# A change to a kernel

A Trainium2 kernel in raw Bass. Each change is traced through the code before it is run; then its result is given, and at the end why.

## The inputs

From the reference program:

~~~python
kernel_name = 'mk_seq_preln_d1_jaxref_r4_f49497'
_drawn_inputs = setup_inputs
def setup_inputs(seed: int=0):
    np.random.seed(seed)
    _w = jnp.asarray
    def _L0_attn_setup():
        import jax, jax.numpy as jnp
        import numpy as np
        D_MODEL = 512
        GN_EPS = 1e-05
        key = jax.random.key(seed)
        ks = jax.random.split(key, 6)
        B, T, D = (4, 512, D_MODEL)
        s = 1.0 / np.sqrt(D)
        return {'x': jax.random.normal(ks[0], (B, T, D), dtype=jnp.float32), 'Wr': jax.random.normal(ks[1], (D, D), dtype=jnp.float32) * s, 'Wk': jax.random.normal(ks[2], (D, D), dtype=jnp.float32) * s, 'Wv': jax.random.normal(ks[3], (D, D), dtype=jnp.float32) * s, 'Wo': jax.random.normal(ks[4], (D, D), dtype=jnp.float32) * s, 'decay': jnp.ones((D,), dtype=jnp.float32) * 0.99, 'gn_weight': jnp.ones((D,), dtype=jnp.float32), 'gn_bias': jnp.zeros((D,), dtype=jnp.float32)}
    _L0_attn_in = _L0_attn_setup()
    def _L0_ffn_setup():
        import jax, jax.numpy as jnp
        import numpy as np
        E = 64
        K = 4
        H = 512
        I = 384
        C = 64
        B, S = (1, 512)
        key = jax.random.key(seed)
        ks = jax.random.split(key, 8)
        sh = 1.0 / np.sqrt(H).astype(np.float32)
        si = 1.0 / np.sqrt(I).astype(np.float32)
        return {'x': jax.random.normal(ks[0], (B, S, H), jnp.float32), 'w_router': jax.random.normal(ks[1], (E, H), jnp.float32) * sh, 'w_gate': jax.random.normal(ks[2], (E, H, I), jnp.float32) * sh, 'w_up': jax.random.normal(ks[3], (E, H, I), jnp.float32) * sh, 'w_down': jax.random.normal(ks[4], (E, I, H), jnp.float32) * si, 'w_sh_gate': jax.random.normal(ks[5], (H, I), jnp.float32) * sh, 'w_sh_up': jax.random.normal(ks[6], (H, I), jnp.float32) * sh, 'w_sh_down': jax.random.normal(ks[7], (I, H), jnp.float32) * si}
    _L0_ffn_in = _L0_ffn_setup()
    _d = {'L0_attn_x': _L0_attn_in['x'], 'L0_attn_Wr': _L0_attn_in['Wr'], 'L0_attn_Wk': _L0_attn_in['Wk'], 'L0_attn_Wv': _L0_attn_in['Wv'], 'L0_attn_Wo': _L0_attn_in['Wo'], 'L0_attn_decay': _L0_attn_in['decay'], 'L0_attn_gn_weight': _L0_attn_in['gn_weight'], 'L0_attn_gn_bias': _L0_attn_in['gn_bias'], 'L0_ffn_w_router': _L0_ffn_in['w_router'], 'L0_ffn_w_gate': _L0_ffn_in['w_gate'], 'L0_ffn_w_up': _L0_ffn_in['w_up'], 'L0_ffn_w_down': _L0_ffn_in['w_down'], 'L0_ffn_w_sh_gate': _L0_ffn_in['w_sh_gate'], 'L0_ffn_w_sh_up': _L0_ffn_in['w_sh_up'], 'L0_ffn_w_sh_down': _L0_ffn_in['w_sh_down']}
    _x0 = _d['L0_attn_x']
    _d['L0_attn_x'] = jax.random.normal(jax.random.fold_in(jax.random.key(seed), 1), (2, 1024, 512), dtype=_x0.dtype)
    del _x0
    return _d
def setup_inputs(seed=0):
    import zlib
    import numpy as np
    out = dict(_drawn_inputs(seed))
    spreads = {'L0_attn_decay': (0.9900000095367432, 0.2),
     'L0_attn_gn_weight': (1.0, 0.2),
     'L0_attn_gn_bias': (0.0, 0.1)}
    factors = {}
    for name, (base, spread) in spreads.items():
        noise = np.random.default_rng([zlib.crc32(name.encode()), seed]).standard_normal(out[name].shape)
        drawn = base * np.exp(spread * noise) if base else spread * noise
        out[name] = jnp.asarray(drawn.astype(out[name].dtype))
    for name, factor in factors.items():
        out[name] = (out[name] * factor).astype(out[name].dtype)
    return out
~~~

## The kernel

This version passes the check below. Parts that the changes do not touch are left out, as marked.

~~~python
from contextlib import ExitStack
import concourse.bass as bass
from concourse import mybir
F32 = mybir.dt.float32
F32R = mybir.dt.float32r
U32 = mybir.dt.uint32
I32 = mybir.dt.int32
BF16 = mybir.dt.bfloat16
ALU = mybir.AluOpType
ACT = mybir.ActivationFunctionType
AX = mybir.AxisListType
P = 128
SEQS, T, D = 2, 1024, 512
TOKENS = SEQS * T
# ... lines 15 to 18 left out
E, TOPK, I, C = 64, 4, 384, 64
IC = I // P
# ... lines 21 to 25 left out
GROUPS = E // 4
# ... lines 27 to 31 left out
LEAD = 3
SHARED = TOKENS // P - LEAD
LATE = TOKENS // P - LEAD
def moe_block(nc, x, wr, wk, wv, wo, decay, gn_w, gn_b, w_router, w_gate, w_up, w_down,
# ... lines 36 to 38 left out
    with ExitStack() as ctx:
# ... lines 40 to 43 left out
        bank = [ctx.enter_context(nc.psum_tensor(f"bank{i}", [P, 512], F32)) for i in range(8)]
        ps_r, ps_k, ps_v, ps_t = bank[0:2], bank[2:4], bank[4:6], bank[6:8]
        ps_y, ps_l, ps_mean = [ps_r[0], ps_v[0], ps_r[1], ps_v[1]], ps_k, ps_k[1]
        ps_g, ps_u, ps_xt, ps_ht, ps_d = bank[0:2], bank[2:4], bank[4], bank[5], bank[6:8]
        ps_tok = ps_ht[:, I:I + P]
# ... lines 49 to 60 left out
        ident = tile("ident", [P, P])
# ... lines 62 to 140 left out
        sg, gu = ([tile(f"{name}{n}", [P, I], at=None if n < 2 else xw_at + i * I * 4) for n in range(3)]
                  for i, name in enumerate(("sg", "gu")))
        guT = [tile(f"guT{n}", [P, IC, P], at=None if n < 2 else st_at + 2048) for n in range(3)]
# ... lines 144 to 160 left out
        def down(r, u, e):
            return slot(r, u)[:, e, 2, :].rearrange("p (c n) -> p c n", c=IC)
        sh_gu = [sh_sb[:, w, :].rearrange("p (c n) -> p c n", c=KC) for w in range(2)]
        sh_dn = sh_sb[:, 2, :].rearrange("p (c n) -> p c n", c=IC)
        def fill_matrix(eng, j, r, u, k):
            for e in range(2):
                src = (w_gate, w_up, w_down)[k][bass.ds(j * 4 + (u * 2 + e), 1)].rearrange("a (p c) n -> (a p) (c n)", p=P)
                for h in range(PIECES):
                    cols = slice(h * W // PIECES, (h + 1) * W // PIECES)
                    eng.dma_start(slot(r, u)[:, e, k, cols], src[:, cols]).then_inc(w_full[(2 * r + u) % SLOTS][k], 16)
        def chunk(ap, c, n=KC):
            return ap.rearrange("p (m c) -> p c m", c=n)[:, c, :]
        def landed(j, thirds, r, u):
            if isinstance(j, int) and j == 0:
                return (1 + u) * ADD
            return (j * 2 + (thirds + (1 - (r == 0) if u == 0 else 2))) * ADD
        def landed_before(j, thirds, r, u):
            return landed(j - 1, thirds - (r == 0), (r + 2) % 3, u)
        def turned_stores(i):
            return 16 * len(range(i, LATE, 4))
        def need(eng, s, v):
            if not isinstance(v, int) or v > 0:
                eng.wait_ge(s, v)
# ... lines 184 to 229 left out
        xg_turned, xT_ready, wcol_ready = sem2("xg_turned"), sem2("xT_ready"), sem2("wcol_ready")
        xS_full = [sem(f"xS_full{r}") for r in range(3)]
        g_ready, u_ready, sg_ready, gu_ready, gu_turned, guT_ready, d_ready = (
            [sem(f"{n}{u}") for u in range(3)]
            for n in ("g_ready", "u_ready", "sg_ready", "gu_ready", "gu_turned", "guT_ready", "d_ready"))
        y_out, ym_ready, yS_ready = sem2("y_out"), sem2("ym_ready"), sem("yS_ready")
        tok_col_ready, tok_row_ready = sem2("tok_col_ready"), sem2("tok_row_ready")
        same_ready, midx_ready, m_ready = sem2("same_ready"), sem2("midx_ready"), sem2("m_ready")
# ... lines 238 to 244 left out
        def xc_place(n):
            i = n % RING if n < TILES else (n - TILES) // 2
            before = 2 if i < 2 else 1
            return x2[n], ring_full[i], 16 * (before + (n // RING if n < TILES else TILES // RING) + 1)
        def turned_after(s):
            return {0: (4,), 1: (5, 6), 2: (7,)}.get(s, ())
        class Steps:
            def __init__(self, eng, s):
                self.eng, self.s, self.base, self.n = eng, s, 0, 0
            def then(self, ins, apart=False):
                self.n += 1
                ins.then_inc(self.s, 1)
# ... lines 257 to 259 left out
            def loop(self, i, per, before):
                self.base, self.n = i * per + before, 0
        block = ctx.enter_context(nc.Block())
        @block.sync
        def _(sp):
# ... lines 265 to 267 left out
            def wait(s, v):
                need(sp, s, v)
                if not isinstance(v, int):
                    sp.nop(nofuse=True)
            def load_matrix(j, r, u, k):
                wait((g_ready, u_ready, d_ready)[k][1 - u], j - 1 + u)
                fill_matrix(sp, j, r, u, k)
            def load_shared_tile(t, r):
                if not isinstance(t, int) or t >= 3:
                    wait(u_ready[2], t + (LEAD - 2))
# ... lines 278 to 330 left out
            def load_even_pair(j, r, matrices=2, shared=True):
                for k in range(matrices):
                    load_matrix(j, r, 0, k)
                    if k == 0 and shared:
                        load_shared_tile(j - 1, (r + 2) % 3)
            def group(j, r, last=False, shared=True):
                for k in range(2):
                    load_matrix(j, r, 1, k)
                if not last:
                    load_even_pair(j + 1, (r + 1) % 3, shared=shared)
            for j in range(1, 3):
                group(j, j, shared=False)
            with sp.Fori(0, (SHARED - 4) // 3) as i:
                for n in range(3):
                    group(i * 3 + (n + 3), n)
            for j in range(SHARED - 1, GROUPS):
                group(j, j % 3, last=j == GROUPS - 1, shared=j < SHARED)
        @block.gpsimd
        def _(pool):
# ... lines 350 to 352 left out
            pool.memset(ident[:, :], 0.0).then_inc(ident_steps, 1)
            pool.wait_ge(ident_steps, 1)
            pool.affine_select(out=ident[:, :], in_=ident[:, :], compare_op=ALU.not_equal, fill=1.0,
# ... lines 356 to 368 left out
            for i in (0, 2):
                for c in range(KC):
                    if c == 0:
                        pool.wait_ge(hi_ready, i + 1)
                    ins = pool.tensor_tensor(w_lo[i][:, c, :], raw[i][:, c, :], w_hi[i][:, c, :].bitcast(F32), ALU.subtract)
                ins.then_inc(lo_ready, 1)
# ... lines 375 to 414 left out
            for s in range(STEPS):
# ... lines 416 to 418 left out
                if s == 1:
# ... lines 420 to 422 left out
                    pool.tensor_copy(ident_half[:, :], ident[:, :])
# ... lines 424 to 457 left out
            def gather(j, r, u):
                need(pool, xg_turned[u], j - 2)
                need(pool, wcol_ready[u], j - 2)
# ... lines 461 to 464 left out
            def add_group(j, thirds, r):
                def add_pair(u, n):
                    pool.wait_ge(midx_ready[u], j + 1)
                    pool.wait_ge(ym_ready[u], j + 1)
                    need(pool, added, n)
# ... lines 470 to 475 left out
                add_pair(0, 0 if isinstance(j, int) and j == 0 else landed_before(j, thirds, r, 1))
                batch = r == 0 and not (isinstance(j, int) and j == 0)
                if batch:
                    tiles = 1 if isinstance(j, int) and j == GROUPS - 1 else 3
                    pool.wait_ge(yS_ready, TOKENS // P if tiles == 1 else j + LEAD)
                    pool.wait_ge(added, landed(j, thirds, r, 0))
# ... lines 482 to 484 left out
                add_pair(1, landed(j, thirds, r, 0) + ADD * batch)
# ... lines 486 to 491 left out
            pool.wait_ge(u_ready[2], LEAD)
# ... lines 493 to 499 left out
            pool.wait_ge(late_stored, 16 * LEAD)
# ... lines 501 to 504 left out
            before = seq.n
            with pool.Fori(0, (GROUPS - 4) // 3) as i:
                seq.loop(i, 6, before)
# ... lines 508 to 511 left out
            seq.base, seq.n = 0, before + 2 * (GROUPS - 4)
            for j in range(GROUPS - 2, GROUPS):
                add_group(j, j // 3, j % 3)
            pool.wait_ge(added, landed(GROUPS - 1, (GROUPS - 1) // 3, (GROUPS - 1) % 3, 1))
        @block.scalar
        def _(act):
# ... lines 518 to 525 left out
            def step(s):
                u = s % 2
                act.wait_ge(r_ready, s + 1)
                need(act, outlo_done, s - 1)
                need(act, stat_done, s - 1)
# ... lines 531 to 536 left out
                need(act, kv_done, s - 1)
# ... lines 538 to 557 left out
            def turned_xw(n):
# ... lines 559 to 562 left out
                last = n - 2
                if 0 <= last < TILES - 2:
                    act.wait_ge(logit_ready, last + 1)
                    act.wait_ge(xwT_stored[last % 4], 16 * (last // 4 + 1))
# ... lines 567 to 576 left out
            def store_late(t):
                act.wait_ge(yS_ready, t + 1)
                act.dma_start(out[(LATE + t) * P:(LATE + t + 1) * P, :], x2[LATE + t][:, :]).then_inc(late_stored, 16)
# ... lines 580 to 605 left out
            turned_x(2)
            turned_x(3)
            high(2)
            act.wait_ge(setup, 3)
            act.wait_ge(const_ready, 1)
            for c in range(KC):
                act.activation(scale[:, c, :], pos_i[:, :], ACT.Exp, scale=dec[:, 3, c:c + 1]).then_inc(setup, 1)
            for c in range(KC):
                act.wait_ge(power_ready, c + 1)
                act.activation(inv[:, c, :], inv[:, c, :], ACT.Exp).then_inc(inv_made, 1)
            for s in range(STEPS):
                step(s)
                if s == 0:
                    output_weights()
                else:
                    out_high(s - 1)
                for n in turned_after(s):
                    turned_x(n)
            out_high(STEPS - 1)
            turned_x(TILES)
            norm_x(TILES + 1, 1)
            for i in range(TILES):
                store_residual(i)
                store_normed(i)
                turned_xw(i)
                store_turned(i)
                if i + 1 < TILES:
                    turned_x(TILES + 1 + i)
                if i + 2 < TILES:
                    norm_x(TILES + 2 + i, 3 + 2 * i)
            for s in range(STEPS, 2 * STEPS):
                step(s)
                if s > STEPS:
                    out_high(s - 1)
                if s == STEPS + 1:
                    exponentials(0)
            out_high(2 * STEPS - 1)
            for n in range(TILES, TILES + 4):
                turned_xw(n)
                store_residual(n)
                store_normed(n)
                store_turned(n)
            for n in range(TILES + 4, 2 * TILES):
                turned_xw(n)
            for n in range(TILES + 4, 2 * TILES):
                store_normed(n)
            exponentials(1)
            for n in range(TILES + 4, LATE):
                store_residual(n)
                store_turned(n)
            def turned_tokens(j, u):
                act.wait_ge(xg_turned[u], j + 1)
                need(act, u_ready[u], j)
                act.activation(xT[u][:, :, :], ps_xt[:, :].rearrange("p (c t) -> p c t", c=KC),
                               ACT.Copy).then_inc(xT_ready[u], 1)
            def silu(j, n, u):
                act.wait_ge(g_ready[n], j + 1)
                need(act, gu_ready[n], j)
                act.activation(sg[n][:, :], ps_g[u][:, 0:I], ACT.Silu).then_inc(sg_ready[n], 1)
# ... lines 665 to 694 stand in the diff
                act.activation(guT[2][:, :, :], ps_xt[:, 0:I].rearrange("p (c t) -> p c t", c=IC),
                               ACT.Copy).then_inc(guT_ready[2], 1)
            silu(0, 2, 1)
            silu(1, 2, 1)
            shared_turn_copy(0)
            shared_turn_copy(1)
            silu(2, 2, 1)
            store_late(0)
            shared_turn_copy(2)
# ... lines 704 to 713 stand in the diff
            for j in range(SHARED - 1, GROUPS):
                group(j, j // 3, j % 3, left=GROUPS - 1 - j)
        @block.vector
        def _(dve):
            seq = Steps(dve, dve_seq)
            norms = [0, 0]
            def give_variance(var):
                dve.tensor_scalar(var_eps[norms[0] % 4][:, :], var, LN_EPS, None, ALU.add).then_inc(var_ready, 1)
                norms[0] += 1
            def take_power():
                norms[1] += 1
                dve.wait_ge(rstd_ready, norms[1])
                return rstd[(norms[1] - 1) % 4]
            def row_stats(src, shifted=False):
                u = norms[0] % 4
                seq.then(dve.bn_stats(stats[:, :], src[:, :]))
                seq.then(dve.bn_aggr(mv[u][:, :], stats[:, :]))
                if shifted:
                    seq.then(dve.tensor_scalar(neg_mean[u][:, :], mv[u][:, 0:1], -1.0, None, ALU.mult))
                give_variance(mv[u][:, 1:2])
            def normalise(src, dst):
                u = norms[1] % 4
                r = take_power()
                return dve.tensor_scalar(dst[:, :], src[:, :], mv[u][:, 0:1], r[:, :], ALU.subtract, ALU.mult)
            def x_stats(n):
                x_tile, full, value = xin_place(n)
                dve.wait_ge(full, value)
                row_stats(x_tile, shifted=n > TILES)
            def x_norm(n):
                need(dve, xn_turned, n - 1)
                normalise(xin_place(n)[0], xn[n % 2]).then_inc(xn_ready, 1)
            def x_low(n):
                bank_n = n % 2 if n < TILES else 1
                i = n % TILES
                dve.wait_ge(xhi_ready, n + 1)
                if n == TILES:
                    dve.wait_ge(k_ready, STEPS)
                for k in range(KC):
                    t = slice(i * P, (i + 1) * P)
                    ins = dve.tensor_tensor(x_lo[k][:, t], ps_t[bank_n][:, k * P:(k + 1) * P],
                                            x_hi[:, k, t].bitcast(F32), ALU.subtract)
                ins.then_inc(xlo_ready, 1)
            def invert(s):
                c, h = s % KC, s // KC
                t = slice(h * HALF, (h + 1) * HALF)
                dve.tensor_scalar(inv[:, c, t], inv[:, c, t], 1e10, None, ALU.min).then_inc(inv_ready, 1)
            def step(s):
                u, c, h = s % 2, s % KC, s % STEPS // KC
                dve.wait_ge(k_ready, s + 1)
                dve.wait_ge(vscaled, s + 1)
                dve.tensor_tensor(kv[:, :], ps_k[u][:, :], v_sb[u][:, :], ALU.mult).then_inc(kv_done, 1)
                dve.wait_ge(kv_done, s + 1)
                seq.then(dve.tensor_tensor_scan(state[u][:, :], ones[:, :].to_broadcast([P, HALF]), kv[:, :],
                                                0.0 if h == 0 else carry[:, c:c + 1], ALU.mult, ALU.add))
                if h == 0:
                    seq.then(dve.tensor_copy(carry[:, c:c + 1], state[u][:, HALF - 1:HALF]))
                dve.wait_ge(rscaled, s + 1)
                dve.tensor_tensor(r_sb[u][:, :], state[u][:, :], r_sb[u][:, :], ALU.mult).then_inc(out_done, 1)
                dve.wait_ge(out_done, s + 1)
# ... lines 773 to 809 left out
            def pick(b, h):
# ... lines 811 to 818 left out
                need(dve, wgt_stored, 16 * b)
# ... lines 820 to 871 left out
            for c in range(KC):
                ins = dve.tensor_tensor(w_lo[1][:, c, :], raw[1][:, c, :], w_hi[1][:, c, :].bitcast(F32), ALU.subtract)
            ins.then_inc(v_lo_ready, 1)
# ... lines 875 to 923 left out
            for s in range(STEPS, 2 * STEPS):
# ... lines 925 to 928 left out
                elif s == STEPS + 1:
                    make_keys(0)
                    best_rounds(0, range(2))
                elif s == STEPS + 2:
                    best_rounds(0, range(2, 5))
                elif s == STEPS + 3:
                    weight_sums(0)
                    best_rounds(0, range(5, 8))
                elif s == STEPS + 5:
                    halves_together()
                    merge_rounds(range(4))
                elif s == STEPS + 6:
# ... lines 941 to 947 left out
            def gated(j, n, u):
                dve.wait_ge(sg_ready[n], j + 1)
                dve.wait_ge(u_ready[n], j + 1)
                need(dve, gu_turned[n], j)
                dve.tensor_tensor(gu[n][:, :], sg[n][:, :], ps_u[u][:, 0:I], ALU.mult).then_inc(gu_ready[n], 1)
            def turn_copy(j, n, src):
                dve.wait_ge(gu_turned[n], j + 1)
                need(dve, d_ready[n], j)
                dve.tensor_copy(guT[n][:, :, :], src[:, 0:I].rearrange("p (c t) -> p c t", c=IC)).then_inc(guT_ready[n], 1)
            residual(TILES)
            for n in range(TILES, 2 * TILES):
                if n + 1 < 2 * TILES:
                    residual(n + 1)
                second_norm(n)
                if n > TILES + 1:
                    take_logits(n - 2)
            pick(1, 0)
            take_logits(2 * TILES - 2)
            take_logits(2 * TILES - 1)
            pick(1, 1)
            make_keys(1)
            best_rounds(1, range(2))
            weight_sums(1)
            gated(0, 2, 1)
            best_rounds(1, range(2, 8))
            gated(1, 2, 1)
            dve.wait_ge(xw_stored[0], 16 * SEQS * TILES // 4)
            dve.wait_ge(best_moved, 2)
            seq.then(dve.tensor_tensor(slots[:, :], best[0:E, :], ps_u[0][0:E, C - 1::-1], ALU.max))
            seq.then(dve.tensor_scalar(bump[:, :], slots[:, :], MEMBER, MEMBER, ALU.is_ge, ALU.mult))
            seq.then(dve.tensor_tensor(slots[:, :], slots[:, :], bump[:, :], ALU.subtract))
            for h in range(2):
                dve.tensor_scalar(tok2[:, h, :], slots[:, :], -1.0, float(TOKENS), ALU.mult, ALU.add).then_inc(tok_ready, 1)
            dve.wait_ge(tok_turned, 1)
            dve.tensor_copy(pair_idx[0:C, :], chunk(ps_g[0][0:C, 0:E], 0, 2)).then_inc(idx_ready, 1)
            dve.tensor_copy(pair_idx[C:P, :], chunk(ps_g[0][C:P, 0:E], 1, 2)).then_inc(idx_ready, 1)
            dve.tensor_copy(pair_tok[0:C, :], chunk(ps_g[0][0:C, 0:E], 0, 2)).then_inc(pair_tok_ready, 1)
            dve.tensor_copy(pair_tok[C:P, :], chunk(ps_g[0][C:P, 0:E], 1, 2)).then_inc(pair_tok_ready, 1)
            dve.memset(twice[:, :], 0.0).then_inc(pair_tok_ready, 1)
            dve.wait_ge(pair_tok_ready, 3)
            def shared_residual(t):
                dve.wait_ge(d_ready[2], t + 1)
                dve.tensor_tensor(x2[LATE + t][:, :], ps_d[1][:, :], x2[LATE + t][:, :], ALU.add).then_inc(yS_ready, 1)
            shared_residual(0)
            gated(2, 2, 1)
            shared_residual(1)
            def merged_out(j, thirds, r, u):
                dve.wait_ge(m_ready[u], j + 1)
                if not isinstance(j, int) or j:
                    dve.wait_ge(added, landed_before(j, thirds, r, u))
                dve.tensor_copy(ym[u][:, :], ps_d[0][:, :]).then_inc(ym_ready[u], 1)
            def same_tokens(j, r, u):
                dve.wait_ge(tok_row_ready[u], j + 1)
                seq.then(dve.tensor_scalar(shared_tok[C:P, :], ps_tok[C:P, 0:C], tok_col[u][C:P, :], None, ALU.is_equal))
                seq.then(dve.tensor_reduce(twice[C:P, :], shared_tok[C:P, :], AX.X, ALU.max))
                dve.scalar_tensor_tensor(out=midx[r][u][:, :], in0=twice[:, :], scalar=float(TOKENS), in1=tok_col[u][:, :],
                                         op0=ALU.mult, op1=ALU.add).then_inc(midx_ready[u], 1)
                dve.wait_ge(wcol_ready[u], j + 1)
# ... lines 1006 to 1033 stand in the diff
            per = (seq.n - before) // 3
            before = seq.n
            with dve.Fori(0, (SHARED - 4) // 3) as i:
                seq.loop(i, 3 * per, before)
                for n in range(3):
                    group(i * 3 + (n + 3), i + 1, n)
            seq.base, seq.n = 0, before + per * (SHARED - 4)
            for j in range(SHARED - 1, GROUPS):
                group(j, j // 3, j % 3, shared=j <= SHARED)
            merged_out(GROUPS - 1, (GROUPS - 1) // 3, (GROUPS - 1) % 3, 1)
        @block.tensor
        def _(pe):
            def turn_x(n):
                pe.wait_ge(xn_ready, n + 1)
                need(pe, xlo_ready, n - 1 if n < TILES else n)
                bank_n = n % 2 if n < TILES else 1
                for c in range(KC):
                    ins = pe.transpose(ps_t[bank_n][:, c * P:(c + 1) * P], chunk(xn[n % 2][:, :], c), ident[:, :])
                ins.then_inc(xn_turned, 1)
            def output_rows():
                pe.wait_ge(vectors_in, 16 * 2)
                pe.wait_ge(raw_in[3], 16)
                for ps, vector in ((ps_v[1], gnw_sb), (ps_k[1], gnb_sb)):
                    for c in range(KC):
                        ins = pe.matmul(ps[:, :], vector[:, c:c + 1].to_broadcast([P, P]), raw[3][:, c, :],
                                        start=(c == 0), stop=(c == KC - 1))
                    ins.then_inc(rows_ready, 1)
            def step(s):
                u, c, h = s % 2, s % KC, s % STEPS // KC
                t = slice(h * HALF, (h + 1) * HALF)
                if s == STEPS:
                    pe.wait_ge(x2_done, TILES)
                    pe.wait_ge(logit_copied, TILES)
                if s % STEPS in (0, KC):
                    pe.wait_ge(xlo_ready, s // STEPS * TILES + (h + 1) * TILES // 2)
                for i, (ps, free, ready) in enumerate(((ps_r, sig_done, r_ready), (ps_v, vcopy_done, v_ready),
                                                       (ps_k, kv_done, k_ready))):
                    if s == 0:
                        pe.wait_ge((lo_ready, v_lo_ready, lo_ready)[i], (1, 1, 2)[i])
                    need(pe, free, s - 1)
                    if s == 1 and i:
                        pe.wait_ge(rows_copied, i)
                    parts = []
                    for k in range(KC):
                        hi, lo = chunk(w_hi[i][:, k, :], c), chunk(w_lo[i][:, k, :], c)
                        parts += [(hi, x_hi[:, k, t]), (hi, x_lo[k][:, t]), (lo, x_hi[:, k, t])]
                    for n, (w, xp) in enumerate(parts):
                        ins = pe.matmul(ps[u][:, :], w, xp, start=(n == 0), stop=(n == len(parts) - 1))
                    ins.then_inc(ready, 1)
            def average(b, n):
                pe.wait_ge(gpart_ready, 2 * b + n + 1)
                pe.matmul(ps_mean[:, n:n + 1], mean_mat[:, :], gmv[:, 0:1] if n == 0 else gtmp[:, 2:3],
                          start=True, stop=True).then_inc(gmean_ready, 1)
            def project(n):
                i, b = n % TILES, n // TILES
                if i in (0, 4):
                    pe.wait_ge(outlo_done, b * STEPS + (KC if i == 0 else STEPS))
                if i < 4:
                    pe.wait_ge((sig_done, vcopy_done)[i % 2], (b + 1) * STEPS - 1 + i // 2)
# ... lines 1093 to 1098 left out
                for m, (o, w) in enumerate(parts):
                    ins = pe.matmul(ps_y[n % 4][:, :], o, w, start=(m == 0), stop=(m == len(parts) - 1))
                ins.then_inc(y_ready, 1)
            def turn_xw(n):
# ... lines 1103 to 1107 left out
                elif b and n < TILES + 2:
# ... lines 1109 to 1111 left out
                for c in range(KC):
                    ins = pe.transpose(ps_t[bank_n][:, c * P:(c + 1) * P], chunk(xw[n][:, :], c), ident[:, :])
                ins.then_inc(xw_turned, 1)
            def router(n):
# ... lines 1116 to 1120 left out
                for c in range(KC):
                    ins = pe.matmul(ps_l[n % 2][:, 0:E], xwT[n][:, c, :], router_sb[:, c, :],
                                    start=(c == 0), stop=(c == KC - 1))
                ins.then_inc(logit_ready, 1)
            def turn_masks(b, h):
# ... lines 1126 to 1129 left out
                for i in range(TILES // 2):
                    ins = pe.matmul(ps_t[0][h * E:(h + 1) * E, i * P:(i + 1) * P], mask[:, h * (TILES // 2) + i, :],
                                    ident_half[:, :], start=True, stop=True)
                ins.then_inc(mask_turned, 1)
            def move_best(b):
                pe.wait_ge(best_ready, b + 1)
                pe.matmul((ps_t[1], ps_u[0])[b][0:E, 0:C], ident[:, E:P], best[:, :], start=True, stop=True).then_inc(best_moved, 1)
            pe.wait_ge(ident_steps, 2)
            for n in range(4):
                turn_x(n)
            for s in range(STEPS):
                step(s)
                if s == 0:
                    output_rows()
                for n in turned_after(s):
                    turn_x(n)
            pe.wait_ge(wo_lo_ready, KC)
            pe.wait_ge(const_ready, 2)
            def first_projections(b):
                project(b * TILES)
                project(b * TILES + 1)
                average(b, 0)
                average(b, 1)
                if b == 0:
                    turn_x(TILES)
                project(b * TILES + 2)
                project(b * TILES + 3)
            first_projections(0)
            pe.wait_ge(router_in, 16)
            for i in range(TILES):
                if i + 4 < TILES:
                    project(i + 4)
                if i:
                    router(i - 1)
                turn_xw(i)
                if i + 1 < TILES:
                    turn_x(TILES + 1 + i)
            router(TILES - 1)
            for s in range(STEPS, 2 * STEPS):
                step(s)
                if s == STEPS + 1:
                    turn_masks(0, 0)
                    turn_masks(0, 1)
                if s == STEPS + 4:
                    move_best(0)
            first_projections(1)
            for i in range(TILES, 2 * TILES):
                if i + 4 < 2 * TILES:
                    project(i + 4)
                turn_xw(i)
                if i > TILES:
                    router(i - 1)
            router(2 * TILES - 1)
            def late_product(t, w, chunks=range(KC)):
                ps, ready = ((ps_g[1], g_ready[2]), (ps_u[1], u_ready[2]))[w]
                need(pe, (sg_ready, gu_ready)[w][2], t)
                for c in chunks:
                    ins = pe.matmul(ps[:, 0:I], xwT[LATE + t][:, c, :], sh_gu[w][:, c, :],
                                    start=(c == 0), stop=(c == KC - 1))
                if c == KC - 1:
                    ins.then_inc(ready, 1)
            def shared_product(j, thirds, r, w):
                pe.wait_ge(xS_full[r], thirds * 16 + 16)
                ps, ready = ((ps_g[1], g_ready[2]), (ps_u[1], u_ready[2]))[w]
                pe.wait_ge((sg_ready, gu_ready)[w][2], j + LEAD)
                for c in range(KC):
# ... lines 1196 to 1207 stand in the diff
                need(pe, yS_ready, t)
                for c in range(IC):
# ... lines 1210 to 1219 stand in the diff
                for c in range(KC):
                    ins = pe.transpose(ps_xt[:, c * P:(c + 1) * P], chunk(xg[r][u][:, 0:D], c), ident[:, :])
                ins.then_inc(xg_turned[u], 1)
            turn_masks(1, 0)
            pe.wait_ge(sh_full, 16 * 3)
            late_product(0, 0, range(2))
            turn_masks(1, 1)
# ... lines 1227 to 1248 stand in the diff
                pe.wait_ge(same_ready[u], j + 1)
# ... lines 1250 to 1262 stand in the diff
                                ins = pe.matmul(ps[e * C:(e + 1) * C, 0:I], xT[u][:, c, e * C:(e + 1) * C],
                                                gate_up(r, u, e, w)[:, c, :], start=(c == 0), stop=(c == KC - 1))
# ... lines 1265 to 1313 stand in the diff
                for n in range(3):
# ... lines 1315 to 1321 stand in the diff
_SWAPPED = {"L0_attn_Wr", "L0_attn_Wk", "L0_attn_Wv", "L0_attn_Wo", "L0_ffn_w_router"}
def kernel(**inputs):
    import numpy as _np
    import concourse.bacc as _bacc
    from concourse import mybir as _mybir
    from concourse.bass_utils import run_bass_kernel_spmd as _run
    nc = _bacc.Bacc("TRN2", target_bir_lowering=False, num_devices=1)
    arrays, args = {}, []
    for name in _ARGS:
        a = _np.asarray(inputs[name])
        if name in _SWAPPED:
            a = a.T
        if name == "L0_attn_x":
            a = a.reshape(-1, a.shape[-1])
        a = _np.ascontiguousarray(a)
        arrays[f"in_{name}"] = a
        args.append(nc.dram_tensor(f"in_{name}", a.shape, _mybir.dt.from_np(a.dtype), kind="ExternalInput").ap())
    shape = inputs["L0_attn_x"].shape
    out = nc.dram_tensor("out_dram", (shape[0] * shape[1], shape[2]), F32, kind="ExternalOutput").ap()
    moe_block(nc, *args, out)
    r = _run(nc, [arrays], core_ids=[0])
    return r.results[0]["out_dram"].reshape(shape)
~~~

## The check

Each version is built for the chip and then run in the instruction-level simulator with its race detector on. The run must end, and the outputs must be finite and agree with the reference within bounds. A version can fail by a data race, a semaphore race, a deadlock, NaN or inf, wrong values, a read of memory that it has not written, or a refusal by the build. The simulator fills memory that was never written with NaN and refuses most reads of bytes that still belong to an earlier tile.

## Change 1, to the kernel above

~~~diff
--- before.py
+++ after.py
@@ -665,30 +665,33 @@
             def shared_out(t, place):
                 act.wait_ge(d_ready[2], t + 1)
                 act.activation(yS[:, place, :], ps_d[1][:, :], ACT.Copy).then_inc(yS_ready, 1)
-            def group(j, thirds, r, left=LEAD):
+            def group(j, thirds, r, left=LEAD, first=False):
                 last, shared = left == 0, 2 <= left < GROUPS - 1
-                def pair_out(u):
-                    act.wait_ge(d_ready[u], j + 1)
-                    need(act, m_ready[u], j)
+                def pair_out(n, u):
+                    act.wait_ge(d_ready[u], n + 1)
+                    need(act, m_ready[u], n)
                     act.activation(y[u][:, :], ps_d[0][:, :], ACT.Copy).then_inc(y_out[u], 1)
-                    if left > u:
-                        fill_matrix(act, j + 1 + u, (r + 1 + u) % 3, 1 - u, 2)
+                silu(j, 0, 0)
+                if not first:
+                    pair_out(j - 1, 1)
+                turned_tokens(j, 1)
+                if not (first or last):
+                    fill_matrix(act, j + 1, (r + 1) % 3, 0, 2)
                 if shared:
                     silu(j + (LEAD - 1), 2, 1)
-                silu(j, 0, 0)
+                if first:
+                    store_late(2)
+                silu(j, 1, 0)
+                pair_out(j, 0)
+                if not last:
+                    turned_tokens(j + 1, 0)
+                    fill_matrix(act, j + 1, (r + 1) % 3, 1, 2)
+                else:
+                    pair_out(j, 1)
                 if shared:
                     if r == 1 and not (isinstance(j, int) and j == 1):
                         act.wait_ge(added, landed(j - 1, thirds, 0, 0) + ADD)
                     shared_out(j + (LEAD - 1), (r + 2) % 3)
-                pair_out(0)
-                if left == GROUPS - 1:
-                    store_late(2)
-                if not last:
-                    turned_tokens(j + 1, 0)
-                silu(j, 1, 0)
-                if not last:
-                    turned_tokens(j + 1, 1)
-                pair_out(1)
             def shared_turn_copy(t):
                 act.wait_ge(gu_turned[2], t + 1)
                 need(act, d_ready[2], t)
@@ -704,10 +707,9 @@
             store_late(1)
             for i in range(4):
                 act.wait_ge(x2_stored[i], turned_stores(i))
-            for u in range(2):
-                turned_tokens(0, u)
+            turned_tokens(0, 0)
             for j in range(3):
-                group(j, 0, j, left=GROUPS - 1 - j)
+                group(j, 0, j, left=GROUPS - 1 - j, first=j == 0)
             with act.Fori(0, (SHARED - 4) // 3) as i:
                 for n in range(3):
                     group(i * 3 + (n + 3), i + 1, n)
@@ -1006,28 +1008,31 @@
                 dve.tensor_scalar(same[u][:, :], ps_tok[:, :], tok_col[u][:, :], wcol[r][u][:, :],
                                   ALU.is_equal, ALU.mult).then_inc(same_ready[u], 1)
             def group(j, thirds, r, shared=True, first=False):
-                for u in range(2):
+                def columns(u):
+                    need(dve, same_ready[u], j)
                     dve.tensor_copy(tok_col[u][:, :], pair_tok[:, bass.ds(j * 2 + u, 1)]).then_inc(tok_col_ready[u], 1)
                     dve.wait_ge(xg_full[r][u], thirds * 16 + 16)
                     dve.tensor_copy(wcol[r][u][0:C, :], xg[r][u][0:C, bass.ds(j * 4 + (D + 2 * u), 1)])
                     dve.tensor_copy(wcol[r][u][C:P, :], xg[r][u][C:P, bass.ds(j * 4 + (D + 2 * u + 1), 1)]).then_inc(wcol_ready[u], 1)
-                dve.wait_ge(tok_col_ready[0], j + 1)
-                same_tokens(j, r, 0)
-                if shared and not first:
+                columns(0)
+                gated(j, 0, 0)
+                turn_copy(j, 0, ps_ht)
+                columns(1)
+                if first:
+                    shared_residual(2)
+                elif shared:
                     gated(j + (LEAD - 1), 2, 1)
                 if not first:
                     merged_out(j - 1, thirds - (r == 0), (r + 2) % 3, 1)
-                gated(j, 0, 0)
+                dve.wait_ge(tok_col_ready[0], j + 1)
+                same_tokens(j, r, 0)
+                gated(j, 1, 0)
+                turn_copy(j, 1, ps_ht)
                 if shared and not first:
-                    turn_copy(j + (LEAD - 1), 2, ps_xt)
-                turn_copy(j, 0, ps_ht)
-                if first:
-                    shared_residual(2)
+                    turn_copy(j + (LEAD - 1), 2, ps_d[1])
+                merged_out(j, thirds, r, 0)
                 dve.wait_ge(tok_col_ready[1], j + 1)
                 same_tokens(j, r, 1)
-                merged_out(j, thirds, r, 0)
-                gated(j, 1, 0)
-                turn_copy(j, 1, ps_ht)
             before = seq.n
             for j in range(3):
                 group(j, 0, j, first=j == 0)
@@ -1196,12 +1201,14 @@
                     ins = pe.matmul(ps[:, 0:I], xS[r][:, c, :], sh_gu[w][:, c, :],
                                     start=(c == 0), stop=(c == KC - 1))
                 ins.then_inc(ready, 1)
-            def turn_shared(t):
+            def turn_shared(t, ps):
                 pe.wait_ge(gu_ready[2], t + 1)
                 if isinstance(t, int) and t < LEAD:
                     need(pe, guT_ready[2], t)
+                else:
+                    pe.wait_ge(yS_ready, t)
                 for c in range(IC):
-                    ins = pe.transpose(ps_xt[:, c * P:(c + 1) * P], chunk(gu[2][:, :], c, IC), ident[:, :])
+                    ins = pe.transpose(ps[:, c * P:(c + 1) * P], chunk(gu[2][:, :], c, IC), ident[:, :])
                 ins.then_inc(gu_turned[2], 1)
             def down_shared(t):
                 pe.wait_ge(guT_ready[2], t + 1)
@@ -1210,10 +1217,9 @@
                     ins = pe.matmul(ps_d[1][:, :], guT[2][:, c, :], sh_dn[:, c, :],
                                     start=(c == 0), stop=(c == IC - 1))
                 ins.then_inc(d_ready[2], 1)
-            def turn_tokens(j, thirds, r, u, shared_done):
+            def turn_tokens(j, thirds, r, u):
                 pe.wait_ge(xg_full[r][u], thirds * 16 + 16)
                 if u == 0:
-                    pe.wait_ge(guT_ready[2], shared_done)
                     need(pe, xT_ready[1], j)
                 else:
                     pe.wait_ge(xT_ready[0], j + 1)
@@ -1227,22 +1233,22 @@
             late_product(0, 0, range(2, KC))
             late_product(0, 1)
             late_product(1, 0)
-            turn_shared(0)
+            turn_shared(0, ps_xt)
             late_product(1, 1)
             down_shared(0)
             late_product(2, 0)
             move_best(1)
-            turn_shared(1)
+            turn_shared(1, ps_xt)
             pe.wait_ge(tok_ready, 2)
             pe.transpose(ps_g[0][:, 0:E], tok2[:, :, :].rearrange("e a s -> e (a s)"), ident[0:E, 0:E]).then_inc(tok_turned, 1)
             late_product(2, 1)
             down_shared(1)
-            turn_shared(2)
+            turn_shared(2, ps_xt)
             pe.wait_ge(idx_ready, 2)
             pe.wait_ge(pair_tok_ready, 3)
             def turn_tokens_of_pair(j, u):
                 pe.wait_ge(tok_col_ready[u], j + 1)
-                need(pe, same_ready[1 - u], j + u)
+                pe.wait_ge(guT_ready[u], j + 1)
                 pe.matmul(ps_tok[:, :], tok_col[u][:, :].to_broadcast([P, P]), ident[:, :],
                           start=True, stop=True).then_inc(tok_row_ready[u], 1)
             def merge_pair(j, u):
@@ -1250,13 +1256,13 @@
                 pe.wait_ge(y_out[u], j + 1)
                 pe.matmul(ps_d[0][:, :], same[u][:, :], y[u][:, :], start=True, stop=True).then_inc(m_ready[u], 1)
             def group(j, thirds, r, last=False, shared=True, first=False):
-                shared_done = j + LEAD if shared else SHARED + LEAD
-                def weights_in(u, k):
+                before = (j - 1, thirds - (r == 0), (r + 2) % 3)
+                def weights_in(thirds, r, u, k):
                     pe.wait_ge(w_full[(2 * r + u) % SLOTS][k], thirds * (2 * FILL) + FILL * ((2 * r + u) // SLOTS + 1))
                 def gate_and_up(u):
                     pe.wait_ge(xT_ready[u], j + 1)
                     for w, (ps, ready) in enumerate(((ps_g[0], g_ready[u]), (ps_u[0], u_ready[u]))):
-                        weights_in(u, w)
+                        weights_in(thirds, r, u, w)
                         need(pe, (sg_ready, gu_ready)[w][1 - u], j + u)
                         for c in range(KC):
                             for e in range(2):
@@ -1265,49 +1271,48 @@
                         ins.then_inc(ready, 1)
                 def turn_gated(n):
                     pe.wait_ge(gu_ready[n], j + 1)
-                    if n == 0:
-                        need(pe, guT_ready[1], j)
-                    else:
-                        pe.wait_ge(guT_ready[0], j + 1)
+                    need(pe, same_ready[1 - n], j + n)
                     for c in range(IC):
                         ins = pe.transpose(ps_ht[:, c * P:(c + 1) * P], chunk(gu[n][:, :], c, IC), ident[:, :])
                     ins.then_inc(gu_turned[n], 1)
-                def down_pair(u):
+                def down_pair(j, thirds, r, u):
                     pe.wait_ge(guT_ready[u], j + 1)
-                    weights_in(u, 2)
+                    weights_in(thirds, r, u, 2)
                     need(pe, ym_ready[1 - u], j + u)
                     for c in range(IC):
                         for e in range(2):
                             ins = pe.matmul(ps_d[0][e * C:(e + 1) * C, :], guT[u][:, c, e * C:(e + 1) * C],
                                             down(r, u, e)[:, c, :], start=(c == 0), stop=(c == IC - 1))
                     ins.then_inc(d_ready[u], 1)
+                gate_and_up(0)
+                if not first:
+                    down_pair(*before, 1)
+                turn_gated(0)
+                turn_tokens(j, thirds, r, 1)
+                if first:
+                    down_shared(LEAD - 1)
+                elif shared:
+                    for w in range(2):
+                        shared_product(*before, w)
+                if not first:
+                    merge_pair(j - 1, 1)
                 turn_tokens_of_pair(j, 0)
+                gate_and_up(1)
+                down_pair(j, thirds, r, 0)
+                turn_gated(1)
                 if shared and not first:
-                    for w in range(2):
-                        shared_product(j - 1, thirds - (r == 0), (r + 2) % 3, w)
-                    merge_pair(j - 1, 1)
-                gate_and_up(0)
-                if not shared:
-                    merge_pair(j - 1, 1)
-                if shared:
-                    pe.wait_ge(xT_ready[1], j + 1)
-                    if not first:
-                        turn_shared(j + (LEAD - 1))
-                turn_gated(0)
-                if shared:
+                    turn_shared(j + (LEAD - 1), ps_d[1])
+                if not last:
+                    turn_tokens(j + 1, thirds + (r + 1) // 3, (r + 1) % 3, 0)
+                merge_pair(j, 0)
+                if shared and not first:
                     down_shared(j + (LEAD - 1))
-                down_pair(0)
                 turn_tokens_of_pair(j, 1)
-                if not last:
-                    turn_tokens(j + 1, thirds + (r + 1) // 3, (r + 1) % 3, 0, shared_done)
-                merge_pair(j, 0)
-                gate_and_up(1)
-                if not last:
-                    turn_tokens(j + 1, thirds + (r + 1) // 3, (r + 1) % 3, 1, shared_done)
-                turn_gated(1)
-                down_pair(1)
-            for u in range(2):
-                turn_tokens(0, 0, 0, u, LEAD)
+                if last:
+                    down_pair(j, thirds, r, 1)
+                    merge_pair(j, 1)
+            pe.wait_ge(guT_ready[2], LEAD)
+            turn_tokens(0, 0, 0, 0)
             for j in range(3):
                 group(j, 0, j, first=j == 0)
             with pe.Fori(0, (SHARED - 4) // 3) as i:
@@ -1315,7 +1320,6 @@
                     group(i * 3 + (n + 3), i + 1, n)
             for j in range(SHARED - 1, GROUPS):
                 group(j, j // 3, j % 3, last=j == GROUPS - 1, shared=j <= SHARED)
-            merge_pair(GROUPS - 1, 1)
 _ARGS = ["L0_attn_x", "L0_attn_Wr", "L0_attn_Wk", "L0_attn_Wv", "L0_attn_Wo", "L0_attn_decay", "L0_attn_gn_weight",
          "L0_attn_gn_bias", "L0_ffn_w_router", "L0_ffn_w_gate", "L0_ffn_w_up", "L0_ffn_w_down",
          "L0_ffn_w_sh_gate", "L0_ffn_w_sh_up", "L0_ffn_w_sh_down"]
~~~

### Trace

1. Hunks in order.
- ACT `group`: `pair_out(n, u)` moves pair (j-1,1) into group j. `turned_tokens(j,1)` moves from group j-1 into group j. Both third-matrix fills, `store_late(2)` and `shared_out` move. Among others it touches y, yS, xT, weight slots, banks 4, 6, 7.
- ACT prologue: only `turned_tokens(0, 0)`; `first` is passed.
- DVE `group`: `columns(u)` with a new wait on `same_ready[u]`. The shared tile's turn copy reads `ps_d[1]`. The order changes.
- PE `turn_shared(t, ps)`: bank 4 for t < 3, bank 7 after, with a new `yS_ready` wait.
- PE `turn_tokens`: the `guT_ready[2]` wait is dropped from it.
- PE `turn_tokens_of_pair`: waits on `guT_ready[u]` instead of `same_ready`.
- PE `group`: `down_pair` of (j-1,1) goes into group j, where `merge_pair` of (j-1,1) already stood and now moves; `turn_gated` waits on `same_ready`. The final `merge_pair` moves into the `last` branch.

2. Bank 5 holds `ps_ht` and `ps_tok`. PE order in group j is `turn_gated(0)`, `turn_tokens_of_pair(j,0)`, `turn_gated(1)`, `turn_tokens_of_pair(j,1)`. Is each write ordered after the previous DVE read?
- `turn_gated(0)` waits `same_ready[1]` >= j, the last `ps_tok` read of group j-1.
- The row write waits `guT_ready[0]` >= j+1, the `ps_ht` copy.
- `turn_gated(1)` waits `same_ready[0]` >= j+1.
- The last row write waits `guT_ready[1]` >= j+1.
`same_ready` is raised by the last `same_tokens` instruction, after both reads of `ps_tok`. The four-step chain closes, which matters because the Trainium skill's PSUM page counts collisions by bank and quadrant rather than by address.

3. Bank 6, `ps_d[0]`. `down_pair(j-1,1)` waits `ym_ready[0]` >= j (its j+u with j-1). `merge_pair(j-1,1)` waits `y_out[1]` >= j. `down_pair(j,0)` waits `ym_ready[1]` >= j. `merge_pair(j,0)` waits `y_out[0]` >= j+1. Writers and the ACT and DVE readers alternate strictly. In the last group, `down_pair(15,1)` waits `ym_ready[0]` >= 16, supplied by `merged_out(15, ..., 0)`.

4. Bank 7, `ps_d[1]`, has a new use. At j=1, t=3: `pe.wait_ge(yS_ready, t)` needs 3, which `shared_residual(2)` provides, so `down_shared(2)` has been read. DVE copies after `gu_turned[2]` >= 4. `down_shared(3)` waits `guT_ready[2]` >= 4 before overwriting. At j=13, t=15, `yS_ready` >= 15 comes from `shared_out(14)` in ACT group 12. `yS_ready` changes producer from DVE to ACT at 3: ACT's fourth increment follows `down_shared(3)`, behind PE's wait for 3. The operand is 384 of 512 fp32 columns, one bank.

5. Bank 4, `ps_xt`. After the change only token transposes use it in groups. The prologue's third shared transpose is read by `shared_turn_copy(2)`; `pe.wait_ge(guT_ready[2], LEAD)` precedes `turn_tokens(0, 0, 0, 0)`. Then u=1 waits `xT_ready[0]` >= j+1 and the next u=0 waits `xT_ready[1]` >= j+1. Dropping `shared_done` loses nothing.

6. Banks 0 to 3. `gate_and_up(0)` waits `sg_ready[1]`, `gu_ready[1]` >= j; `gate_and_up(1)` waits the index-0 pair >= j+1. `shared_product` for tile j+2 waits `sg_ready[2]`, `gu_ready[2]` >= j+2. Those waits are unchanged; at j=1 they need 3, from `silu(2,2,1)` and `gated(2,2,1)`.

7. Do the moved fills overwrite a live matrix? The old fills went from pair 2j to 2j+3 and from 2j+1 to 2j+4. The definition of `slot` is left out; those pairings agree with three slots. New: after `pair_out(j-1,1)` (`d_ready[1]` >= j, pair 2j-1 consumed) the fill is pair 2j+2, and after `pair_out(j,0)` it is 2j+3. Both distances are three again. At j=0 the first fill is skipped, as pair 2 was never filled there before. At j=14 pairs 30 and 31 are filled; at j=15 none. `down_pair(*before, 1)` recomputes thirds: for i=0, n=0, j=3, it is (2, 0, 2), slot index 5, matching its own group's former wait.

8. SBUF reuse.
- `tok_col[u]` is overwritten after `same_ready[u]` >= j, which follows `tok_row_ready`, the PE read.
- `same[1]` is rewritten after `merged_out(j-1,1)`, which waited `m_ready[1]` >= j; `same[0]` after `merged_out(j-1,0)` in the previous group.
- `y[u]` waits `m_ready[u]` >= n.
- `xT[1]` waits `u_ready[1]` >= j.
- `guT[1]` waits `d_ready[1]` >= j, raised early in PE group j.
- `guT[2]` waits `d_ready[2]` >= t.
Each reuse has a wait behind its last reader.

9. Deadlock, first trip. ACT: `turned_tokens(0,0)`, `silu(0,0,0)`, `turned_tokens(0,1)`, then `store_late(2)` needs `yS_ready` 3. DVE reaches `shared_residual(2)` after `gated(0,0,0)`, `turn_copy(0,0)` and `columns(1)`. PE does `gate_and_up(0)`, `turn_gated(0)`, `turn_tokens` u=1, `down_shared(2)`; its guT and yS needs were met in the prologue. None of these waits for ACT past `turned_tokens(0,1)`. Group-0 gathers already had to precede `shared_residual(2)` in the old DVE order, so the pool's wait on `late_stored` does not cut them off.

10. Deadlock, middle trip j=4. PE's early half needs ACT's `silu(4,0,0)`, then `pair_out(3,1)`, which needs PE's `down_pair(3,1)`, itself ahead of `turn_gated(0)`. `merge_pair(3,1)` follows `y_out[1]`. DVE `gated(6,2,1)` needs ACT `silu(6,2,1)` and PE's shared products, both earlier. DVE `merged_out(3,1)` precedes PE's `down_pair(4,0)` need of `ym_ready[1]` >= 4. PE's `turn_shared(6)` precedes DVE's copy, which precedes `merged_out(4,0)`; PE's `merge_pair(4,0)` needs only `same_ready[0]` and `y_out[0]` before it. `same_tokens(4,1)` comes last on DVE, after PE's last row matmul. No cycle.

11. Does the pool close a cycle? ACT's `shared_out(j+2)` now follows `turned_tokens(j+1,0)`, so the batch at r=0 (`yS_ready` >= j+3) depends on gather(j+1,0). Pool lines 486 to 511 are partly left out. In the passing PE order, though, `turn_tokens(j+1, ..., 0)` already stood before `merge_pair(j,0)`, while `add_pair(0)` of group j waits its `ym_ready[0]`. Gather(j+1,0) therefore already precedes all of `add_group(j)`. The u=1 turn is later than before, and `xg_turned[1]` >= j+1 now depends on `ym_ready[0]` >= j, hence on the add of (j-2,0). A gather of j+3 ahead of that add is not shown, and its ring of three makes it implausible, but those lines cannot be checked.

12. yS places. At r=1, `act.wait_ge(added, landed(j - 1, thirds, 0, 0) + ADD)` still precedes `shared_out` into place 0; the batch of j-1 needs `yS_ready` >= j+2, raised in ACT group j-1. No loop arises.

13. Counts. DVE makes four `seq.then` calls per group, as before, so `per` holds. Final trip: ACT does `pair_out(15,0)` and `pair_out(15,1)`, PE ends with `merge_pair(15,1)`, and DVE's trailing `merged_out` finds `m_ready[1]` = 16.

14. No fault was found. The riskiest new access is the shared transpose into `ps_d[1]`; `pe.wait_ge(yS_ready, t)` closes it, with the `guT_ready[2]` wait in `down_shared` behind it. Residual doubt lies in the unseen pool order. The forecast is that the version passes.

Verdict before the run: it passes the check (chance of passing: 86 in 100).

### Result

The version passed the check. It also gave the right result on a Trainium2 chip.

## Why change 1 passed

A near version failed with a data race:

~~~text
RaceCondition: Single-core race (core 0)
WRITE(tok_col1_174) without proper synchronization with prior op READ(tok_col1_174) which is DVE instruction #475, but this WRITE is only synchronized with DVE instructions through #473.
[cut]
~~~

From that version to this one:

~~~diff
--- before.py
+++ after.py
@@ -1009,11 +1009,14 @@
                                   ALU.is_equal, ALU.mult).then_inc(same_ready[u], 1)
             def group(j, thirds, r, shared=True, first=False):
-                for u in range(2):
+                def columns(u):
+                    need(dve, same_ready[u], j)
                     dve.tensor_copy(tok_col[u][:, :], pair_tok[:, bass.ds(j * 2 + u, 1)]).then_inc(tok_col_ready[u], 1)
                     dve.wait_ge(xg_full[r][u], thirds * 16 + 16)
                     dve.tensor_copy(wcol[r][u][0:C, :], xg[r][u][0:C, bass.ds(j * 4 + (D + 2 * u), 1)])
                     dve.tensor_copy(wcol[r][u][C:P, :], xg[r][u][C:P, bass.ds(j * 4 + (D + 2 * u + 1), 1)]).then_inc(wcol_ready[u], 1)
+                columns(0)
                 gated(j, 0, 0)
                 turn_copy(j, 0, ps_ht)
+                columns(1)
                 if first:
                     shared_residual(2)
~~~

The change makes `same_tokens(j, r, 1)` the last Vector work of a group, so column copies left at the head of the next group rewrite `tok_col[1]` close behind its last readers. Those readers are in `same_tokens`: the `is_equal` on `tok_col[u][C:P, :]`, the `scalar_tensor_tensor` with `in1=tok_col[u][:, :]`, and the `tensor_scalar` that ends with `then_inc(same_ready[u], 1)`. In the passing version `columns(u)` opens with `need(dve, same_ready[u], j)`, so the write for group j waits for the last of them in group j-1 to complete.

The near version keeps the loop `for u in range(2):` with no such wait. Its message names `tok_col1_174`: a write whose prior read is DVE #475, while the write is synchronized only through #473. That matches a rewrite of `tok_col[1]` at the head of a group after `same_tokens(..., 1)` at the tail of the one before; which reader is #475 is likely the last `tensor_scalar`, since the message does not print it.

The deciding rule comes from the message: a reader and a later writer on the Vector engine still need a wait or an explicit drain that covers the read. The Trainium skill's VectorE page measures only same-engine read-after-write as unsafe, so it does not settle write-after-read. The diff also splits the loop into `columns(0)` and `columns(1)`; that move alone was not run. By the printed code it also orders the `tok_col[1]` write: `columns(1)` follows `turn_copy(j, 0, ps_ht)`, whose wait on `gu_turned[0]` comes after the wait of `turn_gated(0)` for `same_ready[1]` >= j. The two runs therefore do not separate the new wait from the move.

The trace in hindsight. The forecast was right. Step 8 decided it: it named `same_ready[u]` >= j before the `tok_col[u]` overwrite, though its stated reason, that this follows the PE read, is only half of it; the wait also covers the Vector reads, which is what the near version lacked. Step 14 ranked the bank 7 transpose as riskiest, while the near run points to `tok_col`. Step 4 recounts correctly: `yS_ready` 3 after `shared_residual(2)`, 15 after `shared_out(14)` in group 12. Step 7 rested on the left-out `slot`, and steps 9 and 11 on left-out pool lines; the pass settles those doubts for the simulated run, and the chip run gave the right result.

To carry over. When Vector work is reordered so that a small operand is rewritten soon after its last reader on the same engine, check that a wait or an explicit drain before the write covers that reader; queue order did not satisfy the race detector here.
